# A change to a kernel

A Trainium2 kernel in raw Bass. Each change is traced through the code before it is run; then its result is given, and at the end why.

## The inputs

The reference program's inputs, by name, type and shape:

~~~text
x: float32 [8, 64, 512]
ctx_1024: float32 [8, 256, 256]
L0_xattn_Wq: float32 [512, 2048]
L0_xattn_Wk: float32 [256, 2048]
L0_xattn_Wv: float32 [256, 2048]
L0_xattn_Wo: float32 [2048, 512]
L0_xattn_gq: float32 [128]
L0_xattn_gk: float32 [128]
L0_attn_q_w: float32 [2048, 512]
L0_attn_q_b: float32 [2048]
L0_attn_k_w: float32 [2048, 512]
L0_attn_k_b: float32 [2048]
L0_attn_v_w: float32 [2048, 512]
L0_attn_v_b: float32 [2048]
L0_attn_a_w: float32 [16, 512]
L0_attn_a_b: float32 [16]
L0_attn_b_w: float32 [16, 512]
L0_attn_b_b: float32 [16]
L0_attn_og_w: float32 [2048, 512]
L0_attn_o_w: float32 [512, 2048]
L0_attn_o_b: float32 [512]
L0_ffn_gate_w: float32 [32, 512]
L0_ffn_w1: float32 [32, 512, 352]
L0_ffn_w2: float32 [32, 352, 512]
L0_ffn_w3: float32 [32, 512, 352]
L0_ffn_sw1: float32 [512, 704]
L0_ffn_sw2: float32 [704, 512]
L0_ffn_sw3: float32 [512, 704]
~~~

## The kernel

This version passes the check below. Parts that the changes do not touch are left out, as marked.

~~~python
from contextlib import ExitStack
import concourse.bass as bass
from concourse import mybir
ALU = mybir.AluOpType
ACT = mybir.ActivationFunctionType
AX = mybir.AxisListType
F32 = mybir.dt.float32
F32R = mybir.dt.float32r
I32 = mybir.dt.int32
P = 128
LN_EPS = 1e-5
RMS_EPS = 1e-5
L2_EPS = 1e-12
TOP_K = 6
def perceiver_block(nc, x_in, ctx_in, ctxT_in, Wq, Wk, WkT, Wv, Wo, gq, gk,
# ... lines 16 to 27 left out
    JB = 4
# ... lines 29 to 31 left out
    with stack:
# ... lines 33 to 36 left out
        ps = stack.enter_context(nc.psum_tensor("ps", [P, 8, 512], F32))
# ... lines 38 to 170 left out
        before = sbuf(moe, "before", [P, TT + 1, E])
# ... lines 172 to 214 left out
        k_ps, kT_ready, ksq_ready = sem("k_ps"), sem("kT_ready"), sem("ksq_ready")
# ... lines 216 to 226 left out
        rkB_in = [sem(f"rkB_in{j}") for j in range(JB)]
        rkB_first = sem("rkB_first")
        q_ps, sq_ready, ss_ps, qn_ready = sem("q_ps"), sem("sq_ready"), sem("ss_ps"), sem("qn_ready")
        s_ps, s_ready, nmx_ready, p_ready, pn_ready = sem("s_ps"), sem("s_ready"), sem("nmx_ready"), sem("p_ready"), sem("pn_ready")
        pT_ps, pT_ready, u_ps, u_hi_s, u_ready = sem("pT_ps"), sem("pT_ready"), sem("u_ps"), sem("u_hi_s"), sem("u_ready")
# ... lines 232 to 310 left out
        YB = (0, 1, 2, 3)
        YL = (2, 3, 0, 1)
# ... lines 313 to 336 left out
        def xo_pe(e, i, last=False):
            e.wait_ge(wo_ready, i * 2 + 2)
            e.wait_ge(ao_split, i * 2 + 2)
            for t in range(TT):
                if last and t >= 2:
                    e.wait_ge(s_ready, (i + 1) * 4 + t - 1)
                xo_pe_tile(i, t, YL[t] if last else YB[t])
        def xo_pe_half(e, i, half):
            e.wait_ge(wo_ready, i * 2 + 2)
            e.wait_ge(ao_split, i * 2 + 2)
            for t in (2 * half, 2 * half + 1):
                if t < 2:
                    e.wait_ge(kT_ready, (i + 2) * NK + (2 + t + 1))
                else:
                    e.wait_ge(qn_ready, (i + 2) * 2 + (t - 1))
                xo_pe_tile(i, t, YB[t])
# ... lines 353 to 363 left out
        def xo_dve_tile(e, i, t, banks=YL):
            e.wait_ge(y_ps, i * TT + (t + 1))
            e.tensor_tensor(x[:, t, :], x[:, t, :], ps[:, banks[t], :], ALU.add).then_inc(x_ready, 1)
        def xo_dve(e, i, banks=YB):
            for t in range(TT):
                xo_dve_tile(e, i, t, banks)
        def spans():
            return ((1, 4, 0), (4, 5, 1), (5, 6, 2), (6, 7, 3), (7, HP, None))
        def wo_load(e, W, loads):
            Wr = W.rearrange("(h p) n -> h p n", p=P)
            for k in range(2):
                e.wait_ge(wo_ready, H + k - 1)
                e.dma_start(wo_raw[:, k, :], Wr[k]).then_inc(wo_in[k], 16)
            for i in range(1, len(loads) + 1):
                for k in range(2):
                    e.wait_ge(wo_ready, i * 2 + (H + k - 1))
                    e.dma_start(wo_raw[:, k, :], Wr[i * 2 + k]).then_inc(wo_in[k], 16)
                e.wait_ge(ao_ready, H * 2)
                loads[i - 1]()
            with e.Fori(len(loads) + 1, HP) as i:
                for k in range(2):
                    e.wait_ge(wo_ready, i * 2 + (H + k - 1))
                    e.dma_start(wo_raw[:, k:k + 1, :], Wr[bass.ds(i * 2 + k, 1)].rearrange("h p n -> p h n"))\
                        .then_inc(wo_in[k], 16)
        def wo_act_head(e, i, k):
            e.wait_ge(wo_in[k], i * 16 + (HP + 1) * 16)
            e.wait_ge(ao_ready, i * 2 + (H + k + 1))
            e.wait_ge(wo_mm, i * 2 + (H + k - 1))
            e.activation(wo_h[:, k, :], wo_raw[:, k, :], ACT.Copy).then_inc(wo_hi_s, 1)
            e.activation(ao_h[:, k:k + 1, :], aoT[:, bass.ds(i * 2 + k, 1), :], ACT.Copy).then_inc(ao_hi_s, 1)
        def wo_dve_head(e, i, k):
            e.wait_ge(wo_hi_s, i * 2 + (H + k + 1))
            e.tensor_tensor(wo_l[:, k, :], wo_raw[:, k, :], wo_h[:, k, :], ALU.subtract).then_inc(wo_ready, 1)
            e.wait_ge(ao_hi_s, i * 2 + (AO + k + 1))
            e.tensor_tensor(ao_l[:, k:k + 1, :], aoT[:, bass.ds(i * 2 + k, 1), :], ao_h[:, k:k + 1, :],
                            ALU.subtract).then_inc(ao_split, 1)
        def wo_first(e, head):
            for k in range(2):
                head(e, 0, k)
        def wo_act(e):
            for a, b, between in spans():
                with e.Fori(a, b) as i:
                    for k in range(2):
                        wo_act_head(e, i, k)
                if between is not None:
                    ex_act_w13(e, between // 2, between % 2, 1, between // 2 + 2)
        def wo_dve(e):
            for a, b, between in spans():
                with e.Fori(a, b) as i:
                    for k in range(2):
                        wo_dve_head(e, i, k)
                if between is not None:
                    ex_dve_w13(e, between // 2, between % 2, between + 1, between // 2 + 2)
        def wo_pe_tile(k, t, first=False, last=False):
            tk = slice(t * P, (t + 1) * P)
            return mm3(ps[:, t, :], ao_h[:, k, tk], ao_l[:, k, tk], wo_h[:, k, :], wo_l[:, k, :], first, last)
        def wo_pe_wait(e, i, k):
            e.wait_ge(ao_split, i * 2 + (AO + k + 1))
            e.wait_ge(wo_ready, i * 2 + (H + k + 1))
        def wo_pe_head(e, i, k, first=False):
            wo_pe_wait(e, i, k)
            for t in range(TT):
                m = wo_pe_tile(k, t, first)
            m.then_inc(wo_mm, 1)
        def wo_pe_first(e):
            wo_pe_wait(e, 0, 0)
            for t in range(2):
                wo_pe_tile(0, t, True)
            wo_pe_wait(e, 0, 1)
            for t in range(2):
                wo_pe_tile(1, t)
            e.wait_ge(ao_ready, 2 * H - 1)
            for k in range(2):
                for t in range(2, TT):
                    m = wo_pe_tile(k, t, k == 0)
                m.then_inc(wo_mm, 1)
        def wo_pe(e):
            with e.Fori(1, HP - 1) as i:
                for k in range(2):
                    wo_pe_head(e, i, k)
            wo_pe_head(e, HP - 1, 0)
            wo_pe_wait(e, HP - 1, 1)
            for t in range(TT):
                wo_pe_tile(1, t, last=True).then_inc(y_ps, 1)
            e.wait_ge(y_ps, X2)
            e.sem_inc(wo_mm, 1)
        Q4 = P // 4
        kvb = lambda b: slice(b * SKV, (b + 1) * SKV)
        hcol = lambda k: slice(k * P, (k + 1) * P)
        NK = 8
        KB = (6, 7, 0, 1, 4, 5, 6, 7)
        SSB = 4
        RS4 = float(P) ** -0.25
        def ksq(n):
            c, k = n // 2, n % 2
            if k == 1:
                return ksq_1[:, c * G4:(c + 1) * G4].rearrange("p (a n) -> p a n", a=2)
            return ksq_0[c // 2][:, 2 * (c % 2):2 * (c % 2) + 2, :]
        def xa_act_wq(e, p):
            e.wait_ge(wq_in, p * 16 + 16)
            if not isinstance(p, int) or p > 0:
                e.wait_ge(q_ps, p * 2)
            e.activation(wq_h[:, :, :], wq_raw[:, :, :], ACT.Copy).then_inc(wq_hi_s, 1)
        def xa_act_wk(e, p):
            e.wait_ge(wk_in, p * 16 + 16)
            if not isinstance(p, int) or p > 0:
                e.wait_ge(k_ps, p * NK)
            e.activation(wk_h[:, :, :], wk_raw[:, :, :], ACT.Copy).then_inc(wk_hi_s, 1)
        def xa_act_ksq(e, p, n):
            c, k = n // 2, n % 2
            e.wait_ge(kT_ready, p * NK + (n + 1))
            e.activation(ksq(n), kT[:, k, c * G4:(c + 1) * G4].rearrange("p (a n) -> p a n", a=2), ACT.Square,
                         scale=RS4).then_inc(ksq_ready, 1)
        def xa_dve_kT(e, p, n):
            e.wait_ge(k_ps, p * NK + (n + 1))
            e.tensor_copy(kT[:, n % 2, n // 2 * G4:(n // 2 + 1) * G4], ps[:, KB[n], :]).then_inc(kT_ready, 1)
        def xa_dve_rkT(e, p, bank):
            e.wait_ge(rkT_ps, p + 1)
            e.tensor_copy(rkT[:, :], ps[0:2 * KT, bank, 0:P]).then_inc(rkT_ready, 1)
        def xa_act_wv(e, i):
            e.wait_ge(wv_in, i * 16 + 16)
            if not isinstance(i, int) or i > 0:
                e.wait_ge(ao_ps, i * 2)
            e.activation(wv_h[:, :, :], wv_raw[:, :, :], ACT.Copy).then_inc(wv_hi_s, 1)
        def xa_act_sq(e, p, k):
            e.wait_ge(q_ps, p * 2 + (k + 1))
            e.activation(sq[:, :, k, :], ps[:, 2 + k, :].rearrange("p (b q) -> p b q", b=B), ACT.Square,
                         scale=RS4).then_inc(sq_ready, 1)
        def xa_act_q(e, p, k):
            xa_act_sq(e, p, k)
            xa_act_qn(e, p, k)
        def xa_act_qn(e, p, k):
            e.activation(qn[:, k, :], ps[:, 2 + k, :], ACT.Copy, scale=gqk[:, 2:3]).then_inc(qn_ready, 1)
        def xa_act_exp(e, i, j):
            e.wait_ge(nmx_ready, i * 4 + (j + 1))
            for b in (2 * j, 2 * j + 1):
                last = e.activation(sc[:, b, :], sc[:, b, :], ACT.Exp, bias=nmx[:, 1, b:b + 1], scale=rq[:, b:b + 1],
                                    accum_out=sm[:, b:b + 1])
            last.then_inc(p_ready, 1)
        def xa_act_pT(e, i, j):
            e.wait_ge(pT_ps, i * 4 + (j + 1))
            e.activation(pT[:, 2 * j:2 * j + 2, :, :].rearrange("p b k n -> p (b k n)"), ps[:, 6 + j % 2, :],
                         ACT.Copy).then_inc(pT_ready, 1)
        def xa_act_u(e, i, j):
            e.wait_ge(u_ps, i * 4 + (j + 1))
            e.activation(u_h[:, :, 2 * j:2 * j + 2, :, :].rearrange("p c b k q -> p c (b k q)"),
                         ps[:, 4 + j % 2, :].rearrange("p (c n) -> p c n", c=CC), ACT.Copy).then_inc(u_hi_s, 1)
        def xa_pool_wq(e, p):
            e.wait_ge(wq_hi_s, p + 1)
            e.tensor_tensor(wq_l[:, :, :], wq_raw[:, :, :], wq_h[:, :, :], ALU.subtract).then_inc(wq_ready, 1)
        def xa_wk_low(e, p):
            e.wait_ge(wk_hi_s, p + 1)
            e.tensor_tensor(wk_l[:, :, :], wk_raw[:, :, :], wk_h[:, :, :], ALU.subtract).then_inc(wk_ready, 1)
        def xa_pool_wv(e, i):
            e.wait_ge(wv_hi_s, i + 1)
            e.tensor_tensor(wv_l[:, :, :], wv_raw[:, :, :], wv_h[:, :, :], ALU.subtract).then_inc(wv_ready, 1)
        def xa_dve_scores(e, i, j):
            bb = slice(2 * j, 2 * j + 2)
            e.wait_ge(s_ps, i * 4 + (j + 1))
            if isinstance(i, int) and i == 0:
                e.wait_ge(rkB_first, 32)
            else:
                e.wait_ge(rkB_in[j], i * 32)
            e.tensor_tensor(sc[:, bb, :], ps[:, SB[j], :].rearrange("p (b n) -> p b n", b=2), rkB[:, bb, :],
                            ALU.mult).then_inc(s_ready, 1)
            e.wait_ge(s_ready, i * 4 + (j + 1))
            e.tensor_reduce(nmx[:, 0, bb], sc[:, bb, :], AX.X, ALU.max, negate=True).then_inc(soft_step, 1)
            e.wait_ge(soft_step, i * SOFT + MAX_AT[j])
            e.tensor_tensor(nmx[:, 1, bb], nmx[:, 0, bb], rq[:, bb], ALU.mult).then_inc(nmx_ready, 1)
        def xa_dve_norm(e, i, j):
            bb = slice(2 * j, 2 * j + 2)
            e.wait_ge(p_ready, i * 4 + (j + 1))
            e.reciprocal(rsm[:, bb], sm[:, bb]).then_inc(soft_step, 1)
            e.wait_ge(soft_step, i * SOFT + SUM_AT[j])
            e.tensor_tensor(sc[:, bb, :], sc[:, bb, :], rsm[:, bb].unsqueeze(2).to_broadcast([P, 2, SKV]),
                            ALU.mult).then_inc(pn_ready, 1)
        def xa_act_first_rms(e):
            e.wait_ge(first_ss, 1)
            e.activation(rms[:, B:], ps[:, SSB, B:B + 2 * KT], ACT.Sqrt, bias=eps_k[:, 0:1]).then_inc(first_ss, 1)
# ... lines 543 to 545 left out
        def xa_act_first_rms_q(e):
            e.wait_ge(ss_ps, 1)
            e.activation(rms[:, 0:B], ps[:, SSB, 0:B], ACT.Sqrt, bias=eps_k[:, 0:1]).then_inc(rms_ready, 1)
# ... lines 549 to 551 left out
        def xa_act_rms(e, p):
            e.wait_ge(ss_ps, p + 1)
            e.activation(rms[:, :], ps[:, SSB, 0:B + 2 * KT], ACT.Sqrt, bias=eps_k[:, 0:1]).then_inc(rms_ready, 1)
# ... lines 555 to 557 left out
        def xa_dve_u(e, i, j):
            e.wait_ge(u_hi_s, i * 4 + (j + 1))
            r = lambda a: a[:, :, 2 * j:2 * j + 2, :, :].rearrange("p c b k q -> p c (b k q)")
            e.tensor_tensor(r(u_l), ps[:, 4 + j % 2, :].rearrange("p (c n) -> p c n", c=CC), r(u_h),
                            ALU.subtract).then_inc(u_ready, 1)
# ... lines 563 to 575 left out
        def xa_pe_keys(e, i):
            p = i + 1
            e.wait_ge(wk_ready, p + 1)
            for n in range(NK):
# ... lines 580 to 585 left out
                else:
                    e.wait_ge(kT_ready, p * NK + (n - 5))
                xa_pe_key(e, p, n)
        def xa_pe_ss(e, p):
            e.wait_ge(sq_ready, p * 2 + 2)
            xa_pe_k_ss(e, p)
            xa_pe_q_ss(e).then_inc(ss_ps, 1)
        def xa_pe_k_ss(e, p):
            e.wait_ge(kT_ready, p * NK + NK)
            e.wait_ge(ksq_ready, p * NK + NK)
            for n in range(NK):
                for s in range(4):
                    col = B + n % 2 * KT + n // 2 * 4 + s
                    for r in range(4):
                        at = s % 2 * P + r * Q4
                        m = e.matmul(ps[r * Q4:(r + 1) * Q4, SSB, col:col + 1], ksq(n)[:, s // 2, at:at + Q4],
                                     ones[:, 0:1], start=True, stop=True)
            return m
        def xa_pe_q_ss(e):
            for b in range(B):
                for r in range(4):
                    m = e.matmul(ps[r * Q4:(r + 1) * Q4, SSB, b:b + 1],
                                 sq[:, b, r // 2, r % 2 * Q4:(r % 2 + 1) * Q4], ones[:, 0:1], start=True, stop=True)
            return m
        def xa_pe_rkT(e, p, bank):
            if isinstance(p, int) and p == 0:
                e.wait_ge(first_ss, 3)
            else:
                e.wait_ge(soft_step, p * SOFT + 1)
            e.transpose(ps[0:2 * KT, bank, 0:P], rqk[:, B:B + 2 * KT], ident[:, :]).then_inc(rkT_ps, 1)
# ... lines 616 to 867 left out
        def ex_hT(e, k, u, read=None):
            e.wait_ge(h_ready, u + 1)
            e.wait_ge(hT_ready, u if read is None else read)
# ... lines 871 to 873 left out
        def ex_down(e, k, u, w, landed, bank_free=None):
            e.wait_ge(hT_ready, u + 1)
            if bank_free is not None:
# ... lines 877 to 957 left out
        def ex_act(e, i, k, own, ahead=None, last=False):
# ... lines 959 to 969 left out
            if not isinstance(m, int) or m >= 2:
                ex_act_ob(e, i - 1 if ahead is None else ahead, k)
# ... lines 972 to 998 left out
        def ex_dve(e, i, k, own, ahead=None, last=False):
# ... lines 1000 to 1011 left out
            elif not last:
                ex_dve_give(e, i - 1 if ahead is None else ahead, k)
# ... lines 1014 to 1084 left out
        soft_step, rms_ready, first_ss = sem("soft_step"), sem("rms_ready"), sem("first_ss")
        SOFT = 1 + 2 * JB
# ... lines 1087 to 1091 left out
        def _(e):
# ... lines 1093 to 1119 left out
            rk_r = rk_dram.ap().rearrange("(h k j t) n -> h k j (t n)", k=2, j=JB, t=KT // JB)
# ... lines 1121 to 1131 left out
            def rk_load(p):
                rk_store(p)
                for j in range(JB):
# ... lines 1135 to 1260 left out
            e.wait_ge(small_hi, SP_BETA)
            e.tensor_tensor(bw_l[:, :, :], bw_raw[:, :, :], bw_h[:, :, :], ALU.subtract).then_inc(small_lo, 1)
            e.wait_ge(xn_ready, 2 * TT)
            la_pool_split(e, G_, 0)
            with e.Fori(0, HP - 1) as i:
                for n in range(4):
                    la_pool_split(e, n, i + 1)
            e.wait_ge(x_ready, X2)
            e.memset(below[:, :], 1.0).then_inc(pool_consts, 1)
            e.iota(iota_e[:, :], [[1, P]], base=0, channel_multiplier=0, allow_small_or_imprecise_dtypes=True).then_inc(pool_consts, 1)
            e.iota(part_i[:, 0:1], [[0, 1]], base=0, channel_multiplier=1).then_inc(pool_consts, 1)
            e.iota(spare[:, :], [[0, 1]], base=T + 1, channel_multiplier=1, allow_small_or_imprecise_dtypes=True).then_inc(pool_consts, 1)
            e.iota(tok_1[:, :], [[P, TT]], base=1, channel_multiplier=1, allow_small_or_imprecise_dtypes=True).then_inc(pool_consts, 1)
            e.memset(strict[:, :], 1.0).then_inc(pool_consts, 1)
            e.memset(xe[:, :, :], 0.0).then_inc(pool_consts, 1)
            e.wait_ge(pool_consts, 7)
            e.affine_select(out=below[:, :], in_=below[:, :], compare_op=ALU.is_gt, fill=0.0, base=0,
                            pattern=[[CT, E]], channel_multiplier=-1).then_inc(pool_consts, 1)
            e.affine_select(out=strict[:, :], in_=strict[:, :], compare_op=ALU.is_gt, fill=0.0, base=0,
                            pattern=[[1, P]], channel_multiplier=-1).then_inc(pool_consts, 1)
            e.wait_ge(small_hi, SP_ROUTER)
            e.tensor_tensor(gw_l[:, :, :], gw_raw[:, :, :], gw_h[:, :, :], ALU.subtract).then_inc(small_lo, 1)
            e.iota(iota_t[:, :], [[1, T]], base=0, channel_multiplier=0, allow_small_or_imprecise_dtypes=True).then_inc(pool_consts, 1)
            last_i = last_turn(e)
            e.wait_ge(scratch_io, IO_TOKENS)
            e.wait_ge(take_ready, 2)
            for k in range(2):
                ex_gather(e, k)
            e.wait_ge(xeT_ps, 1)
            e.wait_ge(take_ready, 3)
            ex_gather(e, 0)
            for m in range(4):
                ex_pool(e, m // 2, m % 2)
            with e.Fori(2, last_i) as i:
                ex_pool(e, i, 0)
                ex_pool(e, i, 1)
            ahead_i = turn_ahead(e)
            for k in range(2):
                ex_pool_scatter(e, ahead_i, k)
        @block.scalar
        def _(e):
            e.wait_ge(consts, 6)
            def ctxT_hi(g):
                kv = ctxT_parts[g]
                e.wait_ge(part_arrived[g], 16)
                e.activation(cT_h[:, :, kv], ctxT[:, :, kv], ACT.Copy).then_inc(cT_hi_s, 1)
            e.activation(rms[:, 0:1], eps[:, :], ACT.Copy)
            xa_act_wk(e, 0)
            for g in range(4):
                ctxT_hi(g)
            for n in range(4):
                xa_act_ksq(e, 0, n)
            xa_act_wq(e, 0)
            for n in range(4, 6):
                xa_act_ksq(e, 0, n)
            ln_act_std(e, 0, 0, TT)
            xa_act_ksq(e, 0, 6)
            ln_tile_hi(e, 0, 0)
            xa_act_ksq(e, 0, 7)
            for t in range(1, TT):
                ln_tile_hi(e, 0, t)
            xa_act_first_rms(e)
            xa_act_wk(e, 1)
            e.wait_ge(small_dve, DV_GQK)
            xa_act_q(e, 0, 0)
            xa_act_q(e, 0, 1)
            xa_act_wq(e, 1)
            xa_act_first_rms_q(e)
            def pair(i, more=True, y=None):
                xa_act_exp(e, i, 0)
                xa_act_exp(e, i, 1)
                if y is not None:
                    xo_act_heads(e, y)
                xa_act_wv(e, i)
                xa_act_exp(e, i, 2)
                xa_act_q(e, i + 1, 0)
                xa_act_exp(e, i, 3)
                xa_act_q(e, i + 1, 1)
                for n in range(NK):
                    xa_act_ksq(e, i + 1, n)
# ... lines 1341 to 1349 stand in the diff
                xa_act_pT(e, i, 3)
                xa_act_u(e, i, 2)
                xa_act_u(e, i, 3)
                xo_act_weights(e, i)
            pair(0)
            with e.Fori(1, HP - 2) as i:
                pair(i, y=i - 1)
            pair(HP - 2, False, HP - 3)
            def last_pair(i):
                xa_act_exp(e, i, 0)
                xa_act_exp(e, i, 1)
                xo_act_heads(e, i - 1)
                xa_act_wv(e, i)
                for j in range(2, JB):
                    xa_act_exp(e, i, j)
                xa_act_pT(e, i, 0)
                xa_act_pT(e, i, 1)
                xo_act_weights(e, i)
                la_act_split(e, V_, 0)
                xa_act_u(e, i, 0)
                xa_act_pT(e, i, 2)
                la_act_split(e, K_, 0)
                xa_act_u(e, i, 1)
                xa_act_pT(e, i, 3)
                la_act_split(e, Q_, 0)
                xa_act_u(e, i, 2)
                xo_act_half(e, 0)
                xa_act_u(e, i, 3)
                e.activation(ln_std[:, TT:TT + 1], eps[:, :], ACT.Sqrt)
                xo_act_half(e, 1)
            last_pair(HP - 1)
            ln_act_std(e, 1, 0, 1)
            ln_act_std(e, 1, 1, 2)
            ln_tile_hi(e, 1, 0)
            e.wait_ge(lin_in, 64)
            e.activation(bw_h[:, :, :], bw_raw[:, :, :], ACT.Copy).then_inc(small_hi, 1)
            ln_act_std(e, 1, 2, 3)
            la_act_split(e, G_, 0)
            ln_tile_hi(e, 1, 1)
            ln_act_std(e, 1, 3, 4)
            ln_tile_hi(e, 1, 2)
            ln_tile_hi(e, 1, 3)
            e.wait_ge(small_ps, PS_BETAT)
            e.activation(betaT[:, :], ps[0:H, 6, :], ACT.Copy).then_inc(small_act, 1)
            e.wait_ge(sp_dve, 1)
            e.activation(sp[:, 1, :], sp[:, 1, :], ACT.Exp).then_inc(sp_act, 1)
            e.wait_ge(sp_dve, 2)
            e.activation(sp[:, 3, :], sp[:, 2, :], ACT.Ln).then_inc(sp_act, 1)
            e.wait_ge(small_dve, DV_KQB)
            with e.Fori(0, HP - 1) as i:
                la_act(e, i, True)
            wo_first(e, wo_act_head)
            la_act(e, HP - 1, False)
            wo_act(e)
            ln_act_std(e, 2, 0, 1)
            ln_tile_hi(e, 2, 0)
            e.wait_ge(x_ready, X2)
            e.wait_ge(moe_in, 16)
            e.activation(gw_h[:, :, :], gw_raw[:, :, :], ACT.Copy).then_inc(small_hi, 1)
            ln_act_std(e, 2, 1, TT)
            for t in range(1, TT):
                ln_tile_hi(e, 2, t)
            for u in range(2):
                ex_act_silu(e, u, u)
            e.wait_ge(small_ps, PS_LOGITST)
            e.activation(gateT[:, :], ps[0:E, 4, :], ACT.Copy).then_inc(small_act, 1)
            ex_act_hT(e, 0, 0)
            e.wait_ge(rt_dve, 1)
            for t in range(TT):
                last = e.activation(gate[:, t, :], ps[:, 4, t * E:(t + 1) * E], ACT.Exp, bias=r_small[:, 0, t:t + 1],
                                    accum_out=r_small[:, 1, t:t + 1])
            last.then_inc(rt_act, 1)
            for u in range(2, NSH):
                ex_act_hT(e, (u - 1) % 2, u - 1)
                ex_act_silu(e, u % 2, u)
                if u == NSH - 2:
                    last_act = last_turn(e)
                    ex_act_w13(e, 0, 0, 2, 0)
                    ex_act_w13(e, 0, 1, 2, 0)
            e.wait_ge(h3_ps, NSH)
            ex_act_w13(e, 1, 0, 2, raw_slot(e, 1))
            ex_act_w13(e, 1, 1, 2, raw_slot(e, 1))
            ex_act_xT(e, 0, 0)
            raw = ex_act(e, 0, 0, 0)
            raw = ex_act(e, 0, 1, raw)
            raw = ex_act(e, 1, 0, raw)
            ex_act(e, 1, 1, raw)
            with e.Fori(2, last_act) as i:
                raw = ex_act(e, i, 0, raw_slot(e, i * 2))
                ex_act(e, i, 1, raw)
            ahead_act = turn_ahead(e)
            raw = ex_act(e, last_act, 0, raw_slot(e, last_act * 2), ahead_act)
            ex_act(e, last_act, 1, raw, ahead_act, last=True)
            ex_act_hT_halves(e, last_act * 2 + 1, 1)
            for k in range(2):
                ex_act_ob(e, last_act, k, ob_h)
        @block.vector
        def _(e):
            def ctxT_lo(g):
                kv = ctxT_parts[g]
                e.wait_ge(cT_hi_s, g + 1)
                e.tensor_tensor(cT_l[:, :, kv], ctxT[:, :, kv], cT_h[:, :, kv], ALU.subtract).then_inc(cT_ready, 1)
            xa_wk_low(e, 0)
            for g in range(3):
                ctxT_lo(g)
            xa_dve_kT(e, 0, 0)
            xa_dve_kT(e, 0, 1)
            ctxT_lo(3)
            xa_dve_kT(e, 0, 2)
            xa_dve_kT(e, 0, 3)
            e.wait_ge(x_in_s, 16)
            for t in range(TT):
                ln_stats(e, t)
            ln_mean_var(e)
            for n in range(4, 7):
                xa_dve_kT(e, 0, n)
            ln_tiles_inverse(e, 0, TT, 1)
            for t in range(TT):
                ln_tile_scale(e, t, xn_a)
                if t == 1:
                    xa_dve_kT(e, 0, 7)
            for t in range(TT):
                ln_tile_lo(e, 0, t)
            xa_dve_first_rk(e)
            e.wait_ge(g_in_s, 32)
            e.tensor_tensor(gqk[:, 2:3], gqk[:, 0:1], gqk[:, 1:2], ALU.mult).then_inc(small_dve, 1)
            xa_dve_rkT(e, 0, 6)
            xa_dve_first_rq(e)
            def pair(i, y=None):
                e.wait_ge(soft_step, i * SOFT + 1)
                xa_dve_scores(e, i, 0)
                xa_dve_scores(e, i, 1)
                xa_dve_norm(e, i, 0)
                xa_dve_scores(e, i, 2)
                xa_dve_norm(e, i, 1)
                xa_dve_scores(e, i, 3)
                if y is not None:
                    xo_dve_heads(e, y)
                xa_dve_norm(e, i, 2)
                xa_dve_kT(e, i + 1, 0)
                xa_dve_norm(e, i, 3)
# ... lines 1491 to 1504 stand in the diff
                pair(i, i - 1)
            def added(t):
                xo_dve_tile(e, HP - 1, t)
                ln_tile_stats(e, t, X1 - TT)
            def scaled(t):
                ln_tiles_inverse(e, t, t + 1, t + 2)
                ln_tile_scale(e, t, xn_b)
            def last_pair(i):
                e.wait_ge(soft_step, i * SOFT + 1)
                xa_dve_scores(e, i, 0)
                xa_dve_scores(e, i, 1)
                xa_dve_norm(e, i, 0)
                xa_dve_scores(e, i, 2)
                xa_dve_norm(e, i, 1)
                xa_dve_scores(e, i, 3)
                xo_dve_heads(e, i - 1)
                xa_dve_norm(e, i, 2)
                xa_dve_norm(e, i, 3)
                xo_dve(e, i - 1, YL)
                xa_dve_u(e, i, 0)
                xa_dve_u(e, i, 1)
                xa_dve_u(e, i, 2)
                xo_dve_half(e, 0)
                xa_dve_u(e, i, 3)
                added(0)
                xo_dve_half(e, 1)
                scaled(0)
            last_pair(HP - 1)
            e.wait_ge(ao_split, AO)
            e.sem_inc(ao_ready, H)
            added(1)
            added(2)
            scaled(1)
            ln_tile_lo(e, 1, 0)
            added(3)
            scaled(2)
            ln_tile_lo(e, 1, 1)
            scaled(3)
            ln_tile_lo(e, 1, 2)
            ln_tile_lo(e, 1, 3)
            def add_y(t):
                e.wait_ge(y_ps, X1 + t + 1)
                e.tensor_tensor(x[:, t, :], x[:, t, :], ps[:, t, :], ALU.add).then_inc(x_ready, 1)
            def step(ins):
                steps[0] += 1
                ins.then_inc(dve_step, 1)
                e.wait_ge(dve_step, steps[0])
            e.wait_ge(lin_in, 64)
            e.tensor_scalar(kq_b[:, :, :], kq_b[:, :, :], RSD, None, ALU.mult).then_inc(small_dve, 1)
            e.wait_ge(lin_late, 32)
            for t in range(TT):
                e.tensor_tensor(x[:, t, :], x[:, t, :], ob_B[:, :], ALU.add).then_inc(dve_step, 1)
            steps[0] += TT
            e.wait_ge(dve_step, steps[0])
            step(e.tensor_copy(ones_r[:, :], ones[:, :]))
            e.wait_ge(small_ps, PS_BETA)
            step(e.tensor_tensor(sp[:, 0, :].rearrange("p (t h) -> p t h", h=H), ps[:, 7, 0:TT * H].rearrange("p (t h) -> p t h", h=H),
                                 bb_B[:, :].unsqueeze(1).to_broadcast([P, TT, H]), ALU.add))
            e.scalar_tensor_tensor(sp[:, 1, :], sp[:, 0, :], -1.0, sp[:, 0, :], ALU.mult, ALU.min).then_inc(sp_dve, 1)
            e.wait_ge(sp_act, 1)
            e.tensor_scalar(sp[:, 2, :], sp[:, 1, :], 1.0, None, ALU.add).then_inc(sp_dve, 1)
            e.wait_ge(sp_dve, 2)
            step(e.tensor_scalar(sp[:, 4, :], sp[:, 2, :], 1.0, None, ALU.subtract))
            step(e.scalar_tensor_tensor(sp[:, 5, :], sp[:, 4, :], 0.0, sp[:, 1, :], ALU.is_equal, ALU.mult))
            step(e.tensor_scalar(sp[:, 4, :], sp[:, 4, :], 1e-30, None, ALU.max))
            step(e.reciprocal(sp[:, 4, :], sp[:, 4, :]))
            step(e.tensor_tensor(sp[:, 4, :], sp[:, 4, :], sp[:, 1, :], ALU.mult))
            e.wait_ge(sp_act, 2)
            step(e.tensor_tensor(sp[:, 4, :], sp[:, 4, :], sp[:, 3, :], ALU.mult))
            step(e.tensor_tensor(sp[:, 4, :], sp[:, 4, :], sp[:, 5, :], ALU.add))
            step(e.scalar_tensor_tensor(beta[:, :, :].rearrange("p t h -> p (t h)"), sp[:, 0, :], 0.0, sp[:, 4, :], ALU.max, ALU.add))
            e.wait_ge(mask_ready, 1)
            with e.Fori(0, HP - 1) as i:
                la_dve(e, i)
            wo_first(e, wo_dve_head)
            la_dve(e, HP - 1)
            wo_dve(e)
            add_y(0)
            ln_tile_stats(e, 0, X1)
            add_y(1)
# ... lines 1585 to 1699 left out
                rows = ps[:, 4, LC:LC + 2 * ML]
                step(e.tensor_scalar(tl_f[:, 0, :], rows[:, 0:ML], 0.0, spare[:, 0:1], ALU.is_equal, ALU.mult))
                step(e.scalar_tensor_tensor(tl_f[:, 1, :], rows[:, 0:ML], 1.0, tl_f[:, 0, :], ALU.subtract, ALU.add))
                step(e.tensor_copy(wl[:, :], rows[:, ML:2 * ML]))
                e.tensor_copy(tl[:, :], tl_f[:, 1, :]).then_inc(small_dve, 1)
            router_steps = (router, choices, counts, places, lambda: (lists(), seats()), items, tokens)
            for u in range(NSH):
                if u >= 2:
                    ex_dve_x(e, u - 2)
                ex_dve_h(e, u % 2, u)
                if u == NSH - 2:
                    for n in range(2):
                        ex_dve_w13(e, 0, n, 5 + n, 0)
                if u < len(router_steps):
                    router_steps[u]()
                if u == NSH - 2:
                    e.wait_ge(small_dve, DV_TOKENS)
                    ex_dve_take(e, 0, 0)
                    ex_dve_take(e, 1, 1)
            last_i = last_turn(e)
            ex_dve_w13(e, 1, 0, 7, raw_slot(e, 1))
            ex_dve_xT(e, 0, 0)
            ex_dve_take(e, 2, 0)
            ex_dve_w13(e, 1, 1, 8, raw_slot(e, 1))
            raw = 0
            for m in range(4):
                raw = ex_dve(e, m // 2, m % 2, raw)
            with e.Fori(2, last_i) as i:
                raw = ex_dve(e, i, 0, raw_slot(e, i * 2))
                ex_dve(e, i, 1, raw)
            ahead_i = turn_ahead(e)
            raw = ex_dve(e, last_i, 0, raw_slot(e, last_i * 2), ahead_i)
            ex_dve(e, last_i, 1, raw, ahead_i, last=True)
            ex_dve_hT_low(e, last_i * 2 + 1, 1)
            ex_dve_ob_low(e, last_i, 0)
            ex_dve_ob_low(e, last_i, 1)
            e.wait_ge(y0_in, 16)
            e.wait_ge(scratch_io, IO_X)
            for t in range(TT):
                e.wait_ge(part_arrived[t], 32)
                e.tensor_tensor(x[:, t, :], y_back[0][:, t, :], y_back[1][:, t, :], ALU.add).then_inc(y_sum, 1)
            for t in range(TT):
                e.wait_ge(last_ps, t + 1)
                e.wait_ge(y_sum, t + 1)
                e.tensor_tensor(x[:, t, :], x[:, t, :], ps[:, t, :], ALU.add).then_inc(out_ready, 1)
        @block.tensor
        def _(e):
            e.wait_ge(consts, 2)
            for _ in range(21):
                e.matmul(ps[:, 0, 0:P], ones[:, :], ones[:, :], start=True, stop=True)
            e.wait_ge(consts, 6)
            e.wait_ge(wk_ready, 1)
            for n in range(NK):
                if n % 2 == 0:
                    e.wait_ge(cT_ready, n // 2 + 1)
                if n >= 6:
                    e.wait_ge(kT_ready, n - 5)
                xa_pe_key(e, 0, n)
            for t in range(TT):
                if t < 2:
                    e.wait_ge(kT_ready, t + 5)
                ln_tile_pe(e, 0, t, xn_a)
            xa_pe_k_ss(e, 0).then_inc(first_ss, 1)
            e.wait_ge(xT_ready, TT)
            xa_pe_q(e, 0, 0)
            xa_pe_rkT(e, 0, 6)
            xa_pe_q(e, 0, 1)
            e.wait_ge(sq_ready, 2)
            xa_pe_q_ss(e).then_inc(ss_ps, 1)
            def pair(i, y=None):
                for j in range(JB):
                    if j == 2 and y is None:
                        e.wait_ge(rms_ready, 1)
                    if j >= 2 and y is not None:
                        e.wait_ge(u_ready, y * 4 + (j + 1))
                    xa_pe_scores(e, i, j)
                if y is not None:
                    xa_pe_ao(e, y)
                xa_pe_q(e, i + 1, 0)
                xa_pe_q(e, i + 1, 1)
# ... lines 1780 to 1794 stand in the diff
                xa_pe_pT(e, i, 3)
                xa_pe_u(e, i, 2)
                xa_pe_u(e, i, 3)
            pair(0)
            with e.Fori(1, HP - 1) as i:
                pair(i, i - 1)
            def last_pair(i):
                for j in range(JB):
                    if j >= 2:
                        e.wait_ge(u_ready, (i - 1) * 4 + (j + 1))
                    xa_pe_scores(e, i, j)
                    if j == 2:
                        e.wait_ge(u_ready, (i - 1) * 4 + 4)
                        xa_pe_ao(e, i - 1)
                xo_pe(e, i - 1, last=True)
                xa_pe_pT(e, i, 0)
                xa_pe_pT(e, i, 1)
                xa_pe_u(e, i, 0)
                xa_pe_pT(e, i, 2)
                xa_pe_u(e, i, 1)
                xa_pe_pT(e, i, 3)
                xa_pe_u(e, i, 2)
                e.wait_ge(wv_ready, i + 1)
                e.wait_ge(u_ready, i * 4 + 2)
                e.wait_ge(pT_ready, i * 4 + 4)
                for k in range(2):
                    xa_pe_ao_half(0, k).then_inc(ao_ps, 1)
                xa_pe_u(e, i, 3)
                e.wait_ge(wo_ready, i * 2 + 2)
                e.wait_ge(x_ready, i * TT)
                e.wait_ge(ao_split, i * 2 + 2)
                xo_pe_tile(i, 0, YL[0])
                e.wait_ge(u_ready, i * 4 + 4)
                for k in range(2):
                    xa_pe_ao_half(1, k).then_inc(ao_ps, 1)
                xo_pe_tile(i, 1, YL[1])
                e.wait_ge(ao_split, AO)
                xo_pe_tile(i, 2, YL[2])
                ln_tile_pe(e, 1, 0, xn_b)
                xo_pe_tile(i, 3, YL[3])
            last_pair(HP - 1)
            e.wait_ge(y_ps, X1)
            e.sem_inc(wo_mm, H)
            la_pe_first(e)
            with e.Fori(1, HP) as i:
                la_pe(e, i)
            wo_pe_first(e)
            wo_pe(e)
            def gate_logits():
                e.wait_ge(small_lo, SP_ROUTER)
                e.wait_ge(xT_ready, 3 * TT)
                for c in range(DC):
                    m = mm3(ps[0:E, 4, :], gw_h[:, c, :], gw_l[:, c, :], xT_hi[:, c, :], xT_lo[:, c, :], c == 0, c == DC - 1)
                m.then_inc(small_ps, 1)
            def logits():
                e.wait_ge(small_act, AC_LOGITS)
                for t in range(TT):
                    m = e.transpose(ps[:, 4, t * E:(t + 1) * E], gateT[:, t * P:(t + 1) * P], ident[0:E, 0:E])
                m.then_inc(small_ps, 1)
            def running():
                e.wait_ge(rt_dve, 2)
                e.wait_ge(pool_consts, 9)
                at = slice(P, P + TT * E)
                e.matmul(ps[:, 4, at], strict[:, :], chosen[:, :, :].rearrange("p t n -> p (t n)"), start=True, stop=False)
                e.matmul(ps[:, 4, at], ones[:, :], before[:, 0:TT, :].rearrange("p t n -> p (t n)"), start=False, stop=True)
                m = e.matmul(ps[:, 4, 2 * P:2 * P + 1], chosen4[:, :, :].rearrange("p n j -> p (n j)"), ones[:, 0:1],
                             start=True, stop=True)
                m.then_inc(small_ps, 1)
            def prefix():
                e.wait_ge(small_dve, DV_VALID)
                c = 2 * P + 1
                e.matmul(ps[:, 4, c:c + 1], strict[:, :], cnt[:, 1:2], start=True, stop=True)
                e.matmul(ps[:, 4, c + 1:c + 2], ones[:, :], cnt[:, 1:2], start=True, stop=True)
                e.matmul(ps[:, 4, c + 2:c + 2 + E], valid_B[:, :], below[:, :], start=True, stop=True).then_inc(small_ps, 1)
            def order():
                e.wait_ge(small_dve, DV_ORDER)
                for n, at in enumerate((LC, LC + ML, 2 * P)):
                    m = e.matmul(ps[0:1, 4, at:at + ML], part[:, n:n + 1], m_hot[:, :], start=True, stop=True)
                m.then_inc(small_ps, 1)
            def tokens():
# ... lines 1875 to 1965 left out
~~~

## The check

Each version is built for the chip and then run in the instruction-level simulator with its race detector on. The run must end, and the outputs must be finite and agree with the reference within bounds. A version can fail by a data race, a semaphore race, a deadlock, NaN or inf, wrong values, a read of memory that it has not written, or a refusal by the build. The simulator fills memory that was never written with NaN and refuses most reads of bytes that still belong to an earlier tile.

## Change 1, to the kernel above

~~~diff
--- before.py
+++ after.py
@@ -1341,9 +1341,9 @@
                 if more:
                     xa_act_wq(e, i + 2)
                     xa_act_wk(e, i + 2)
-                xa_act_rms(e, i + 1)
                 xa_act_pT(e, i, 0)
                 xa_act_pT(e, i, 1)
+                xa_act_rms(e, i + 1)
                 xa_act_u(e, i, 0)
                 xa_act_pT(e, i, 2)
                 xa_act_u(e, i, 1)
@@ -1491,14 +1491,11 @@
                 for n in range(1, NK):
                     xa_dve_kT(e, i + 1, n)
                 if y is not None:
-                    xo_dve_tile(e, y, 0, YB)
-                    xo_dve_tile(e, y, 1, YB)
+                    xo_dve(e, y)
                 xa_dve_rq(e, i + 1)
-                if y is not None:
-                    xo_dve_tile(e, y, 2, YB)
-                    xo_dve_tile(e, y, 3, YB)
+                xa_dve_u(e, i, 0)
                 xa_dve_rkT(e, i + 1, 5)
-                for j in range(JB):
+                for j in range(1, JB):
                     xa_dve_u(e, i, j)
             pair(0)
             with e.Fori(1, HP - 1) as i:
@@ -1780,15 +1777,15 @@
                 xa_pe_keys(e, i)
                 if y is not None:
                     xo_pe_half(e, y, 0)
-                xa_pe_ss(e, i + 1)
-                if y is not None:
                     xo_pe_half(e, y, 1)
                 else:
                     e.wait_ge(ctx_in_s, 16)
-                xa_pe_rkT(e, i + 1, 5)
+                e.wait_ge(kT_ready, i * NK + 2 * NK)
                 xa_pe_pT(e, i, 0)
                 xa_pe_pT(e, i, 1)
+                xa_pe_ss(e, i + 1)
                 xa_pe_u(e, i, 0)
+                xa_pe_rkT(e, i + 1, 5)
                 xa_pe_pT(e, i, 2)
                 e.wait_ge(rkT_ready, i + 2)
                 xa_pe_u(e, i, 1)
~~~

### Trace

1. The diff, in order.
 - ACT `pair`: `xa_act_rms(e, i + 1)` (reads bank 4, waits `ss_ps`, increments `rms_ready`) moves behind `xa_act_pT` 0 and 1 (banks 6, 7).
 - DVE `pair`: the four `xo_dve_tile` calls become `xo_dve(e, y)`, all ahead of `xa_dve_rq`. `xa_dve_u(e, i, 0)` (bank 4) moves ahead of `xa_dve_rkT(…, 5)`, and the loop starts at 1.
 - PE `pair`: both `xo_pe_half` calls come together. A wait `kT_ready >= i*NK + 2*NK` is added. `xa_pe_ss` (bank 4) moves behind pT 0 and 1, and `xa_pe_rkT` (bank 5) moves behind `xa_pe_u(e, i, 0)` (bank 4).

2. DVE `xo_dve`. Its default is `banks=YB` = (0, 1, 2, 3), the banks the four old calls named, and it waits `y_ps` i*TT + t+1. Could it starve? PE issues both halves before the added wait. `xo_pe_half` with half 1 waits `qn_ready` (y+2)*2 + 1 and + 2; with y = i-1 those are the two `qn` of pair i+1, which ACT makes before its pT. No cycle here.

3. Does pT overwrite keys not yet copied out? pT writes `6 + j % 2`, and KB[6], KB[7] are 6 and 7. Formerly `xa_pe_ss` brought `kT_ready` p*NK + NK. With p = i+1 that is i*8 + 16, exactly the added wait: 16 at i = 0, 24 at i = 1, 56 at i = 5. DVE issues all eight `xa_dve_kT(e, i + 1, n)` ahead of `xo_dve`, so the wait is reachable and the moved wait is covered.

4. Deadlock through ACT and DVE? ACT waits `pT_ps` for 0 and 1, issued by PE before ss. PE ss needs `sq_ready` and `ksq_ready`, which ACT issued before pT. `xa_act_rms` then gets `ss_ps`, and DVE `xa_dve_rq` can follow. DVE u(0) needs `u_hi_s`, from ACT u(0), from PE u(0), which stands before rkT. PE rkT waits `soft_step` p*SOFT + 1. The body of `xa_dve_rq` is left out, but `pair`'s opening wait on `soft_step` i*SOFT + 1 matches its step. DVE rkT follows u(0), and PE waits `rkT_ready` i+2 only after pT(2). The printed chain has no cycle.

5. Bank 5: rkT writes it and DVE `xa_dve_rkT` reads it. PE u(1), bank 4 + 1 = 5, stays behind `rkT_ready` i+2, so the transposed values are out before the overwrite.

6. Bank 4: does anything keep PE u(0) off the sums until ACT has read them? `SSB = 4`. `xa_pe_ss` writes columns 0 to B + 2*KT of `ps[:, SSB, …]` and ends in `.then_inc(ss_ps, 1)`. ACT reads `ps[:, SSB, 0:B + 2 * KT]` after `ss_ps` >= p+1. `xa_act_u` reads `ps[:, 4 + j % 2, :]`, so u(0) of PE fills bank 4.

7. In the old order rkT stood between them on PE: `e.wait_ge(soft_step, p * SOFT + 1)` passes only after DVE's rq, which follows `rms_ready`. That wait freed bank 4. Now PE runs ss, then u(0), then rkT, so the wait comes one step late.

8. Could another wait do it? The body of `xa_pe_u` is left out. Its natural need is `pT_ready` i*4 + 1, and ACT's pT(0) and pT(1) now stand in front of rms, so even `pT_ready` i*4 + 2 says nothing about rms. Any later ACT signal, `pT_ready` + 3, needs PE's pT(2), behind u(0). A wait on `u_ready` of the previous pair is older too. Only `rms_ready` or `soft_step` would serve, and no printed line has them there.

9. Trip i = 0: ss raises `ss_ps` to 2; ACT starts the Sqrt on bank 4 while PE starts u(0) into the same bank and partitions. Trip i = 1: `ss_ps` 3, the same; trip i = 5: `ss_ps` 7, the same. The Trainium skill's PSUM page says that a TensorE write against a ScalarE read in one bank and quadrant is a collision with wrong data. In-order TensorE does not order ACT's read.

10. The `last_pair` functions have neither ss nor rms, so they are untouched.

11. Forecast: the unordered bank 4 access between `xa_act_rms` and `xa_pe_u(e, i, 0)` should be met first, in pair 0. Wrong norms would follow from it, but the race detector should report first. The remaining doubt is the unseen body of `xa_pe_u`.

Verdict before the run: it fails with a data race (chance of passing: 9 in 100).

### Result

The version failed with a data race.

~~~text
PsumBankConflict: PSUM bank conflict (core 0): Activation READ(ps) and the earlier PE WRITE(ps) both use PSUM bank 4, partitions 0-31, and nothing orders them: the earlier instruction is PE instruction #534 and engine Activation is only synchronized with PE instructions through #526.
Prior Instruction I-4679 :  PE Matmult out=[dt.float32@ps_set+2432:[[4096, 128], [1, 128]]] in=[dt.float32@pT_set+384:[[2048, 128], [1, 128]], dt.float32@ctx_set+896:[[4096, 128], [1, 128]]] start_tensor_calc=False stop_tensor_calc=True tile_size=(128, 128) tile_position=(0, 0)  update:S[u_ps]++1
Current Instruction I-1499 : ACT Activation wait:S[ss_ps]>=2 out=[dt.float32@rms_set:[[40, 128], [1, 40]]] in=[dt.float32@ps_set+2048:[[4096, 128], [1, 40]], dt.float32@eps_k_set:[[1, 128], [1, 1]], 1, 0] func=ActivationFunctionType.Sqrt  update:S[rms_ready]++1
~~~

## Trying a fix

Steps 6 to 9 found it: PE #534, the matmul that raises `u_ps`, writes bank 4 at `ps`+2432, while Activation's Sqrt, let go by `ss_ps` >= 2, reads 40 columns at `ps`+2048. `xa_pe_u(e, i, 0)` needs a wait for `rms_ready` >= i + 2.

~~~diff
--- before.py
+++ after.py
@@ -1785,4 +1785,5 @@
                 xa_pe_pT(e, i, 1)
                 xa_pe_ss(e, i + 1)
+                e.wait_ge(rms_ready, i + 2)
                 xa_pe_u(e, i, 0)
                 xa_pe_rkT(e, i + 1, 5)
~~~

`xa_act_first_rms_q` makes `rms_ready` 1 and the Sqrt of pair i + 1 makes it i + 2, so PE fills bank 4 only after that read. ACT reaches the Sqrt after pT 0 and 1, which PE has issued, so no cycle appears. The next increment needs a later `ss_ps`, behind this wait. The remaining risk is a left-out body, such as `xa_dve_rq` reading bank 4 itself; that is unlikely. Chance of passing: 87 in 100.

The patched version passed the check.

The pass confirms that `rms_ready` >= i + 2 orders ACT's Sqrt before u(0) and that the printed order then ends without deadlock; the patched version was not run on a chip. It cures the fault and keeps each move. It gives up the overlap of u(0) with that Sqrt. A `soft_step` wait there could likely serve too. That `xa_dve_rq` reads no bank 4 was a guess at left-out lines.

## Why change 1 failed

The rule that decides the case stands in the message and in the Trainium skill's PSUM page: a TensorE write and a ScalarE read of one bank and quadrant need an order, even at disjoint columns. In the passing kernel the `soft_step` wait of `xa_pe_rkT` stood ahead of u(0) and supplied it, if the left-out `xa_dve_rq` waits for `rms_ready`, as its place suggests. ACT's Sqrt also stood ahead of its pT 0 and 1 there, so a `pT_ready` wait in the left-out `xa_pe_u` would have ordered it too; the change moved the Sqrt behind both. On hardware the result could be wrong: that page reports collisions with wrong data, and the sums could likely be overwritten first (not run).

The trace in hindsight. Steps 6 to 8 decided it, and the message bears out step 9's count for pair 0. Recounted, 16, 24 and 56 for `kT_ready` and 2, 3 and 7 for `ss_ps` hold. Steps 7 and 8 rested on the left-out bodies of `xa_dve_rq` and `xa_pe_u`; the result settles the second, since no wait there ordered PE behind the Sqrt. Steps 4 and 5, no cycle and bank 5 safe behind `rkT_ready`, agree with the pass of the patched version, which keeps the order ss, u(0), rkT.

To carry over. When a matmul group is moved ahead of a PE instruction whose wait also freed a PSUM bank, or the bank's reader is moved later on its own engine, check that the group's bank still has its last reader ordered before it.
